# Bilinear pair kernel (raw Bass): one more product of tensor-engine lead over the reductions, and a reordered first-round prologue of loads and hi/lo splits

A Trainium2 kernel in raw Bass, reviewed for correctness before it was run.

## The reference

~~~python
import numpy as np
import jax
import jax.numpy as jnp
def _softmax(x, axis=-1):
    return jax.nn.softmax(x, axis=axis)
def _gelu(x):
    return jax.nn.gelu(x, approximate=True)
def _silu(x):
    return jax.nn.silu(x)
def _sigmoid(x):
    return jax.nn.sigmoid(x)
def _layernorm(x, axis=-1, eps=1e-05):
    m = jnp.mean(x, axis=axis, keepdims=True)
    v = jnp.var(x, axis=axis, keepdims=True)
    return (x - m) / jnp.sqrt(v + eps)
def _scatter_add(tgt, idx, src, axis=0):
    return tgt.at[idx].add(src)
def _segment_sum(src, seg, n):
    return jax.ops.segment_sum(src, seg, n)
kernel_name = 'mk_rec_standalone_d1_rec_r8_6602d1'
def setup_inputs(seed: int=0):
    np.random.seed(seed)
    _w = jnp.asarray
    def _rec_inputs():
        import jax
        import jax.numpy as jnp
        _rk = jax.random.key(seed)
        r_x = 7.22013e-05 + 1.00017 * jax.random.normal(jax.random.fold_in(_rk, 1), (2048, 32, 64), jnp.float32)
        return r_x
    r_x = _rec_inputs()
    def _L0_rec_setup():
        import jax, jax.numpy as jnp
        import numpy as np
        key = jax.random.key(seed)
        k1, k2 = jax.random.split(key)
        B, F, D = (512, 32, 64)
        P = F * (F - 1) // 2
        x = jax.random.normal(k1, (B, F, D), dtype=jnp.float32)
        W = jax.random.normal(k2, (P, D, D), dtype=jnp.float32) * (1.0 / np.sqrt(D))
        return {'x': x, 'W': W}
    _L0_rec_all = _L0_rec_setup()
    _L0_rec_in = {k: v for k, v in _L0_rec_all.items() if k in ('W',)}
    del _L0_rec_all
    return {'r_x': r_x, 'L0_rec_W': _L0_rec_in['W']}
def reference(r_x, L0_rec_W):
    import jax
    import jax.numpy as jnp
    def _L0_rec_ref(x, W):
        import jax, jax.numpy as jnp
        import numpy as np
        F = x.shape[1]
        idx_i, idx_j = np.triu_indices(F, k=1)
        xi = x[:, idx_i, :]
        xj = x[:, idx_j, :]
        left = jnp.einsum('bpd,pde->bpe', xi, W)
        out = jnp.sum(left * xj, axis=-1)
        return out
    y = _L0_rec_ref(r_x, L0_rec_W)
    return y
_drawn_inputs = setup_inputs
def setup_inputs(seed=0):
    import zlib
    import numpy as np
    out = dict(_drawn_inputs(seed))
    spreads = {}
    factors = {}
    for name, (base, spread) in spreads.items():
        noise = np.random.default_rng([zlib.crc32(name.encode()), seed]).standard_normal(out[name].shape)
        drawn = base * np.exp(spread * noise) if base else spread * noise
        out[name] = jnp.asarray(drawn.astype(out[name].dtype))
    for name, factor in factors.items():
        out[name] = (out[name] * factor).astype(out[name].dtype)
    return out
~~~

## The kernel before

This version passed the check below.

~~~python
from contextlib import ExitStack
import numpy as np
import concourse.bass as bass
from concourse import mybir
F32 = mybir.dt.float32
F32R = mybir.dt.float32r
ALU = mybir.AluOpType
BATCH, FIELDS, DIM = 2048, 32, 64
PAIRS = FIELDS * (FIELDS - 1) // 2
P = 128
COLS = 512
HALVES = 2
TILE = HALVES * COLS
TILES = BATCH // TILE
CHUNKS = FIELDS // 2
ROUNDS = CHUNKS // 2
STEPS = CHUNKS
GROUP = 4
GROUPS = STEPS // GROUP
GCOLS = GROUP * 2 * P
BATCHES = GROUPS * HALVES
RSTEPS = STEPS * HALVES
ALL_ROUNDS = TILES * ROUNDS
UNITS = 4
FIRST_UNITS = 2
RING = 2 * GROUP
BUFFERS = 3
OUT_ROWS = 4 * 2 * (2 * STEPS // 4)
def left_age(s):
    before = [x % BUFFERS for x in range(RSTEPS)] + [x % BUFFERS for x in range(s)]
    return next(d for d in range(1, RSTEPS) if before[len(before) - d] == s % BUFFERS)
def round_blocks(u):
    found = []
    for n in range(STEPS - 1):
        t = u + n + 1
        a, c = (u, t) if t < CHUNKS else (CHUNKS - 1 - u, 2 * CHUNKS - 1 - t)
        found += [(2 * a + b, [2 * c, 2 * c + 1]) for b in range(2)]
    return found + [(2 * a + 1, [2 * a]) for a in (u, CHUNKS - 1 - u)]
def bilinear_kernel(nc, xT, w, out):
    x_chunks = xT.rearrange("(c p) b -> p c b", p=P)
    with ExitStack() as ctx:
        def sb(name, shape, dt=F32):
            return ctx.enter_context(nc.sbuf_tensor(name, shape, dt))
        def sem(name):
            return ctx.enter_context(nc.semaphore(name))
        x_nat = sb("x_nat", [P, CHUNKS, TILE])
        x_raw = sb("x_raw", [P, 2, TILE])
        x_split = sb("x_split", [P, 2 * UNITS, TILE], F32R)
        w_raw = sb("w_raw", [P, 2, GCOLS])
        w_hi = sb("w_hi", [P, 2, GCOLS], F32R)
        w_lo = sb("w_lo", [P, 2, GCOLS], F32R)
        prod = sb("prod", [P, RING, 2, COLS])
        out_rows = sb("out_rows", [P, HALVES, COLS])
        ones = sb("ones", [P, 62])
        left = ctx.enter_context(nc.psum_tensor("left", [P, BUFFERS, 2, COLS], F32))
        sums = ctx.enter_context(nc.psum_tensor("sums", [P, HALVES, COLS], F32))
        nat_in = [sem(f"nat_in{c}") for c in range(CHUNKS)]
        x_in = [sem(f"x_in{k}") for k in range(2)]
        w_in = [sem(f"w_in{k}") for k in range(2)]
        ones_zero = sem("ones_zero")
        ones_ready = sem("ones_ready")
        x_hi = sem("x_hi")
        x_first = sem("x_first")
        x_ready = sem("x_ready")
        w_hi_done = sem("w_hi_done")
        w_ready = sem("w_ready")
        left_ready = sem("left_ready")
        prod_ready = sem("prod_ready")
        summed = sem("summed")
        rows_out = sem("rows_out")
        stored = sem("stored")
        block = ctx.enter_context(nc.Block())
        def second(u, n):
            return (u + (n + 1)) // CHUNKS if n >= STEPS // 2 else 0
        @block.sync
        def _(sp):
            def load_w(u, g):
                slot, src = g % 2, w[GROUPS * u + g]
                for half in range(2):
                    sp.dma_start(w_raw[64 * half:64 * half + 64, slot, :], src).then_inc(w_in[slot], 16)
            def load_x(tile, u, k):
                field = 2 * u + k if k < 2 else 2 * (CHUNKS - 1) + (k - 2) - 2 * u
                for half in range(2):
                    sp.dma_start(x_raw[64 * half:64 * half + 64, k % 2, :],
                                 xT[bass.ds(field * DIM, DIM), tile * TILE:(tile + 1) * TILE]
                                 ).then_inc(x_in[k % 2], 16)
            def load_nat(tile, c):
                sp.dma_start(x_nat[:, c, :], x_chunks[:, c, tile * TILE:(tile + 1) * TILE]
                             ).then_inc(nat_in[c], 16)
            def loads(tile, u, nat=()):
                rnd = tile * ROUNDS + u
                ends = isinstance(u, int) and u == ROUNDS - 1
                then = (tile + 1, 0) if ends else (tile, u + 1)
                for g in range(GROUPS):
                    if not (isinstance(rnd, int) and GROUPS * rnd + g < 2):
                        sp.wait_ge(w_ready, GROUPS * rnd + g - 1)
                    load_w(u, g)
                    if g == 2 and nat:
                        sp.wait_ge(prod_ready, RSTEPS * rnd)
                        for nat_tile, c in nat:
                            load_nat(nat_tile, c)
                    if then[0] < TILES:
                        sp.wait_ge(x_ready, UNITS * (rnd + 1) + g - 1 - FIRST_UNITS)
                        load_x(*then, g)
            load_x(0, 0, 0)
            load_w(0, 0)
            load_x(0, 0, 1)
            for c in range(1, 5):
                load_nat(0, c)
            load_w(0, 1)
            for k in (2, 3):
                sp.wait_ge(x_first, k - 1)
                load_x(0, 0, k)
            for c in (*range(5, CHUNKS), 0):
                load_nat(0, c)
            for g in range(GROUPS):
                if g >= 2:
                    sp.wait_ge(w_ready, g - 1)
                    load_w(0, g)
                sp.wait_ge(x_ready, UNITS + g - 1 - FIRST_UNITS)
                load_x(0, 1, g)
            for tile in range(TILES):
                more = tile < TILES - 1
                if tile > 0:
                    loads(tile, 0, nat=[(tile, c) for c in range(ROUNDS - 1, CHUNKS)])
                for u in range(1, ROUNDS):
                    loads(tile, u, nat=[(tile + 1, u - 1)] if more else [])
        @block.scalar
        def _(act):
            def w_high(rnd, g):
                act.wait_ge(w_in[g % 2], 32 * (2 * rnd + g // 2 + 1))
                act.copy(w_hi[:, g % 2, :], w_raw[:, g % 2, :]).then_inc(w_hi_done, 1)
            def x_high(rnd, k):
                act.wait_ge(x_in[k % 2], 32 * (2 * rnd + k // 2 + 1))
                act.copy(x_split[:, UNITS * (rnd % 2) + k, :], x_raw[:, k % 2, :]).then_inc(x_hi, 1)
            def rows_from_psum(rnd):
                act.wait_ge(summed, BATCHES * rnd)
                for h in range(HALVES):
                    act.copy(out_rows[:, h, :], sums[:, h, :]).then_inc(rows_out, 1)
            def store_rows(rnd):
                act.wait_ge(rows_out, HALVES * rnd)
                for c in range(4):
                    act.dma_start(out[rnd - 1, 16 * c:16 * c + 16, :, :],
                                  out_rows[32 * c:32 * c + 16, :, :]).then_inc(stored, 16)
            def split(rnd, more=True):
                act.wait_ge(left_ready, RSTEPS * rnd - 8)
                w_high(rnd, 0)
                act.wait_ge(left_ready, RSTEPS * rnd)
                w_high(rnd, 1)
                if more:
                    x_high(rnd + 1, 0)
                rows_from_psum(rnd)
                act.wait_ge(left_ready, RSTEPS * rnd + 8)
                w_high(rnd, 2)
                store_rows(rnd)
                if more:
                    x_high(rnd + 1, 1)
                    x_high(rnd + 1, 2)
                act.wait_ge(left_ready, RSTEPS * rnd + 16)
                w_high(rnd, 3)
                if more:
                    x_high(rnd + 1, 3)
                act.wait_ge(stored, 64 * rnd)
            x_high(0, 0)
            w_high(0, 0)
            x_high(0, 1)
            w_high(0, 1)
            x_high(0, 2)
            x_high(0, 3)
            x_high(1, 0)
            act.wait_ge(left_ready, 8)
            w_high(0, 2)
            x_high(1, 1)
            x_high(1, 2)
            act.wait_ge(left_ready, 16)
            w_high(0, 3)
            x_high(1, 3)
            with act.Fori(1, ALL_ROUNDS - 1) as rnd:
                split(rnd)
            split(ALL_ROUNDS - 1, more=False)
            rows_from_psum(ALL_ROUNDS)
            store_rows(ALL_ROUNDS)
            act.wait_ge(stored, 64 * ALL_ROUNDS)
        @block.gpsimd
        def _(pool):
            def w_low(rnd, g, fields=None):
                if fields is not None:
                    pool.wait_ge(x_ready, fields)
                pool.wait_ge(w_hi_done, GROUPS * rnd + g + 1)
                pool.tensor_tensor(w_lo[:, g % 2, :], w_raw[:, g % 2, :], w_hi[:, g % 2, :].bitcast(F32),
                                   ALU.subtract).then_inc(w_ready, 1)
            def x_low(rnd, k, groups=None):
                if groups is not None:
                    pool.wait_ge(w_ready, groups)
                slot = UNITS * (rnd % 2) + k
                pool.wait_ge(x_hi, UNITS * rnd + k + 1)
                pool.tensor_tensor(x_split[64:128, slot, :], x_raw[64:128, k % 2, :],
                                   x_split[64:128, slot, :].bitcast(F32), ALU.subtract).then_inc(x_ready, 1)
            def split(rnd):
                fields, groups = UNITS * (rnd + 1) - FIRST_UNITS, GROUPS * rnd
                w_low(rnd, 0, fields=fields)
                w_low(rnd, 1)
                x_low(rnd + 1, 0, groups=groups + 2)
                w_low(rnd, 2, fields=fields + 1)
                x_low(rnd + 1, 1, groups=groups + 3)
                x_low(rnd + 1, 2)
                w_low(rnd, 3, fields=fields + 3)
                x_low(rnd + 1, 3, groups=groups + 4)
            w_low(0, 0)
            w_low(0, 1)
            x_low(0, 2, groups=2)
            x_low(0, 3)
            x_low(1, 0)
            w_low(0, 2, fields=3)
            x_low(1, 1, groups=3)
            x_low(1, 2)
            w_low(0, 3, fields=5)
            x_low(1, 3, groups=4)
            with pool.Fori(1, ALL_ROUNDS - 1) as rnd:
                split(rnd)
            w_low(ALL_ROUNDS - 1, 0, fields=UNITS * ALL_ROUNDS - FIRST_UNITS)
            for g in range(1, GROUPS):
                w_low(ALL_ROUNDS - 1, g)
        @block.vector
        def _(dve):
            dve.memset(ones[:, :], 0.0).then_inc(ones_zero, 1)
            dve.wait_ge(ones_zero, 1)
            dve.memset(ones[0:64, 30:31], 1.0)
            dve.memset(ones[64:128, 31:32], 1.0).then_inc(ones_ready, 1)
            for k in range(FIRST_UNITS):
                dve.wait_ge(x_hi, k + 1)
                dve.tensor_tensor(x_split[64:128, k, :], x_raw[64:128, k % 2, :],
                                  x_split[64:128, k, :].bitcast(F32), ALU.subtract).then_inc(x_first, 1)
            def multiply(tile, u, q, k):
                rnd = tile * ROUNDS + u
                g, h = q // HALVES, q % HALVES
                n, s = GROUP * g + k, GROUP * q + k
                cols = slice(h * COLS, (h + 1) * COLS)
                to, frm = prod[:, GROUP * (q % 2) + k], left[:, s % BUFFERS]
                if isinstance(u, int) and u == 0:
                    for c in ((n + 1,) if n < STEPS - 1 else (0, CHUNKS - 1)):
                        dve.wait_ge(nat_in[c], 16 * (tile + 1))
                if k == 0 and not (isinstance(rnd, int) and rnd == 0 and q < 2):
                    dve.wait_ge(summed, BATCHES * rnd + q - 1)
                dve.wait_ge(left_ready, RSTEPS * rnd + s + 1)
                if n == STEPS - 1:
                    for b, c in enumerate((u, CHUNKS - 1 - u)):
                        last = dve.tensor_tensor(to[:, b:b + 1, :], frm[:, b:b + 1, :],
                                                 x_nat[:, bass.ds(c, 1), cols], ALU.mult)
                else:
                    t = u + (n + 1)
                    if n >= STEPS // 2:
                        t = (t + second(u, n) * (2 * CHUNKS - 1 - 2 * t)) % CHUNKS
                    last = dve.tensor_tensor(to, frm, x_nat[:, bass.ds(t, 1), cols].broadcast_to((P, 2, COLS)),
                                             ALU.mult)
                last.then_inc(prod_ready, 1)
            def whole_round(tile, u):
                for q in range(BATCHES):
                    for k in range(GROUP):
                        multiply(tile, u, q, k)
            for tile in range(TILES):
                whole_round(tile, 0)
                with dve.Fori(1, ROUNDS) as u:
                    whole_round(tile, u)
        @block.tensor
        def _(pe):
            def product(rnd, u, s, first=False):
                q, k = s // GROUP, s % GROUP
                g, h = q // HALVES, q % HALVES
                n = GROUP * g + k
                if k == 0 and h == 0:
                    pe.wait_ge(w_ready, GROUPS * rnd + g + 1)
                if first and s == 0:
                    pe.wait_ge(x_first, FIRST_UNITS)
                elif s == 0:
                    pe.wait_ge(x_ready, UNITS * rnd + 2 - FIRST_UNITS)
                if n == STEPS // 2 and h == 0:
                    pe.wait_ge(x_ready, UNITS * (rnd + 1) - FIRST_UNITS)
                if not (first and s < BUFFERS):
                    pe.wait_ge(prod_ready, RSTEPS * rnd + s - left_age(s) + 1)
                for b in range(2):
                    unit = UNITS * (rnd % 2) + (1 + 2 * b if n == STEPS - 1 else 2 * second(u, n) + b)
                    slot, col = g % 2, (2 * k + b) * P
                    to, x_i = left[:, s % BUFFERS, b, :], x_split[:, unit, h * COLS:(h + 1) * COLS]
                    pe.matmul(to, w_hi[:, slot, col:col + P], x_i, start=True, stop=False)
                    last = pe.matmul(to, w_lo[:, slot, col:col + P], x_i, start=False, stop=True)
                last.then_inc(left_ready, 1)
            def reduce(rnd, q, first=False):
                pe.wait_ge(prod_ready, RSTEPS * rnd + GROUP * (q + 1))
                if q < HALVES and not first:
                    pe.wait_ge(rows_out, HALVES * (rnd - 1) + q + 1)
                for j in range(2 * GROUP):
                    row, m = 32 * (j % 4), 2 * (q // HALVES) + j // 4
                    last = pe.matmul(sums[row:row + 32, q % HALVES, :], ones[:, 30 - 2 * m:62 - 2 * m],
                                     prod[:, GROUP * (q % 2) + j // 2, j % 2, :],
                                     start=(m == 0), stop=(m == 2 * GROUPS - 1))
                last.then_inc(summed, 1)
            def whole_round(rnd, u, first=False, final=False):
                for q in range(BATCHES):
                    for s in range(GROUP * q + 2, GROUP * q + 6):
                        if s < RSTEPS:
                            product(rnd, u, s, first)
                        elif not final:
                            product(rnd + 1, 0, s - RSTEPS)
                    reduce(rnd, q, first)
            pe.wait_ge(ones_ready, 1)
            product(0, 0, 0, first=True)
            product(0, 0, 1, first=True)
            whole_round(0, 0, first=True)
            with pe.Fori(1, ALL_ROUNDS - 1) as rnd:
                whole_round(rnd, rnd % ROUNDS)
            whole_round(ALL_ROUNDS - 1, ROUNDS - 1, final=True)
def kernel(r_x, L0_rec_W):
    import concourse.bacc as bacc
    from concourse.bass_utils import run_bass_kernel_spmd
    x = np.asarray(r_x)
    W = np.asarray(L0_rec_W)
    xT = np.ascontiguousarray(x.transpose(1, 2, 0).reshape(FIELDS * DIM, BATCH))
    pair_of = {(int(i), int(j)): p for p, (i, j) in enumerate(zip(*np.triu_indices(FIELDS, k=1)))}
    w = np.zeros((ROUNDS, GROUPS, DIM, 2 * GROUP, 2, DIM), W.dtype)
    place = np.zeros(PAIRS, np.int64)
    for r in range(ROUNDS):
        for k, (i, js) in enumerate(round_blocks(r)):
            for h, j in enumerate(js):
                p = pair_of[min(i, j), max(i, j)]
                w[r, k // (2 * GROUP), :, k % (2 * GROUP), h, :] = W[p] if i < j else W[p].T
                place[p] = r * OUT_ROWS + 16 * (k % 4) + 2 * (k // 4) + h
    w = w.reshape(ROUNDS * GROUPS, DIM, GCOLS)
    nc = bacc.Bacc("TRN2", target_bir_lowering=False, num_devices=1)
    xT_dram = nc.dram_tensor("xT_dram", xT.shape, F32, kind="ExternalInput").ap()
    w_dram = nc.dram_tensor("w_dram", w.shape, F32, kind="ExternalInput").ap()
    out_dram = nc.dram_tensor("out_dram", (ALL_ROUNDS, OUT_ROWS, HALVES, COLS), F32, kind="ExternalOutput").ap()
    bilinear_kernel(nc, xT_dram, w_dram, out_dram)
    r = run_bass_kernel_spmd(nc, [{"xT_dram": xT, "w_dram": w}], core_ids=[0])
    got = np.asarray(r.results[0]["out_dram"]).reshape(TILES, ROUNDS * OUT_ROWS, TILE)
    return np.ascontiguousarray(got[:, place, :].transpose(0, 2, 1).reshape(BATCH, PAIRS))
~~~

## The change

The tensor engine now runs `LEAD = BUFFERS` (three) products ahead of the ones-matrix reduction instead of two, so that all three `left` buffers are filled before a reduction holds up the queue. The first round's prologue is reordered to match consumption: the natural-layout chunks arrive group by group, interleaved with the weight groups and the last two x units of round 0. Round 1's x units are loaded and split only after all four weight groups of round 0. The steady-state loops of the sync, scalar, GpSimd and vector engines stay as they were.

~~~diff
--- before.py
+++ after.py
@@ -24,8 +24,9 @@
 UNITS = 4
 FIRST_UNITS = 2
 RING = 2 * GROUP
 BUFFERS = 3
+LEAD = BUFFERS
 OUT_ROWS = 4 * 2 * (2 * STEPS // 4)
 def left_age(s):
     before = [x % BUFFERS for x in range(RSTEPS)] + [x % BUFFERS for x in range(s)]
     return next(d for d in range(1, RSTEPS) if before[len(before) - d] == s % BUFFERS)
@@ -104,22 +105,21 @@
                         load_x(*then, g)
             load_x(0, 0, 0)
             load_w(0, 0)
             load_x(0, 0, 1)
-            for c in range(1, 5):
-                load_nat(0, c)
-            load_w(0, 1)
-            for k in (2, 3):
-                sp.wait_ge(x_first, k - 1)
-                load_x(0, 0, k)
-            for c in (*range(5, CHUNKS), 0):
-                load_nat(0, c)
             for g in range(GROUPS):
-                if g >= 2:
-                    sp.wait_ge(w_ready, g - 1)
-                    load_w(0, g)
-                sp.wait_ge(x_ready, UNITS + g - 1 - FIRST_UNITS)
-                load_x(0, 1, g)
+                for n in range(GROUP * g, GROUP * g + GROUP):
+                    load_nat(0, (n + 1) % CHUNKS)
+                if g + 1 < GROUPS:
+                    if g >= 1:
+                        sp.wait_ge(w_ready, g)
+                    load_w(0, g + 1)
+                if g < 2:
+                    sp.wait_ge(x_first, g + 1)
+                    load_x(0, 0, 2 + g)
+            for k in range(UNITS):
+                sp.wait_ge(x_ready, UNITS + k - 1 - FIRST_UNITS)
+                load_x(0, 1, k)
             for tile in range(TILES):
                 more = tile < TILES - 1
                 if tile > 0:
                     loads(tile, 0, nat=[(tile, c) for c in range(ROUNDS - 1, CHUNKS)])
@@ -166,16 +166,13 @@
             x_high(0, 1)
             w_high(0, 1)
             x_high(0, 2)
             x_high(0, 3)
-            x_high(1, 0)
-            act.wait_ge(left_ready, 8)
-            w_high(0, 2)
-            x_high(1, 1)
-            x_high(1, 2)
-            act.wait_ge(left_ready, 16)
-            w_high(0, 3)
-            x_high(1, 3)
+            for g in (2, 3):
+                act.wait_ge(left_ready, 8 * (g - 1))
+                w_high(0, g)
+            for k in range(UNITS):
+                x_high(1, k)
             with act.Fori(1, ALL_ROUNDS - 1) as rnd:
                 split(rnd)
             split(ALL_ROUNDS - 1, more=False)
             rows_from_psum(ALL_ROUNDS)
@@ -209,14 +206,13 @@
             w_low(0, 0)
             w_low(0, 1)
             x_low(0, 2, groups=2)
             x_low(0, 3)
-            x_low(1, 0)
-            w_low(0, 2, fields=3)
-            x_low(1, 1, groups=3)
-            x_low(1, 2)
-            w_low(0, 3, fields=5)
-            x_low(1, 3, groups=4)
+            w_low(0, 2, fields=2)
+            w_low(0, 3)
+            x_low(1, 0, groups=4)
+            for k in range(1, UNITS):
+                x_low(1, k)
             with pool.Fori(1, ALL_ROUNDS - 1) as rnd:
                 split(rnd)
             w_low(ALL_ROUNDS - 1, 0, fields=UNITS * ALL_ROUNDS - FIRST_UNITS)
             for g in range(1, GROUPS):
@@ -296,17 +292,17 @@
                                      start=(m == 0), stop=(m == 2 * GROUPS - 1))
                 last.then_inc(summed, 1)
             def whole_round(rnd, u, first=False, final=False):
                 for q in range(BATCHES):
-                    for s in range(GROUP * q + 2, GROUP * q + 6):
+                    for s in range(GROUP * q + LEAD, GROUP * (q + 1) + LEAD):
                         if s < RSTEPS:
                             product(rnd, u, s, first)
                         elif not final:
                             product(rnd + 1, 0, s - RSTEPS)
                     reduce(rnd, q, first)
             pe.wait_ge(ones_ready, 1)
-            product(0, 0, 0, first=True)
-            product(0, 0, 1, first=True)
+            for s in range(LEAD):
+                product(0, 0, s, first=True)
             whole_round(0, 0, first=True)
             with pe.Fori(1, ALL_ROUNDS - 1) as rnd:
                 whole_round(rnd, rnd % ROUNDS)
             whole_round(ALL_ROUNDS - 1, ROUNDS - 1, final=True)
~~~

## The check

The check is the build for the chip, then a run in the instruction-level simulator with its race detector on. The run must end, and the outputs must be finite and agree with the reference within bounds. The ways it can end:

A. it passes
B. a data race: two accesses to the same memory (SBUF, PSUM or DRAM) that nothing orders, a PSUM bank conflict among them
C. a semaphore race: a wait that different increments can meet, or an increment or clear that is not ordered with a wait and can change what the wait sees
D. deadlock or hang: instructions wait on each other for ever, whether the build finds the cycle, the simulator stops, or the run times out
E. NaN or inf turns up in an output or on the way
F. wrong values: finite, but they differ from the reference by more than the check allows
G. a read of memory that was never written or still holds another tile's data, or an access out of bounds
H. the build refuses the kernel: no space, an operand or instruction that the hardware rules do not allow, or a check of the builder such as low-precision accumulation
I. the chip stops the program with an error

## The review, before the run

**Tensor-engine order (least trusted place).** Products 0..2 are issued first. Batch q then issues s = 4q+3..4q+6 and `reduce(q)`. Batch 7 issues 31 and then steps 0, 1, 2 of the next round. Every step of every round is issued once. The final round skips s ≥ 32, and Fori trip 14 has already issued steps 0..2 of round 15.

**Deadlock between product, multiply and reduce.**
- Product 4q+6 waits for `prod_ready` ≥ 32·rnd+4q+4, so multiplies up to 4q+3 must be done.
- Those multiplies wait for `summed` ≥ 8·rnd+q−1, which is reduce q−2 and sits earlier in the tensor queue.
- At the wrap, 32 mod 3 = 2, so `left_age` is 2, 2, 5 for steps 0, 1, 2. The waits are 32r+31, 32r+32 and 32r+30.
- Multiply 31 needs only reduces 0..5 of its round, so `reduce(rnd, 7)` behind these products is not part of a cycle.

**`left` buffers.** The new early product (rnd+1, step 2) writes buffer 2. Step 29 read that buffer last, and the wait for 32r+30 covers multiply 29. In round 0, `first and s < BUFFERS` skips the wait for three untouched buffers only.

**`prod` ring and `sums`.** The ring is guarded by `summed`. `reduce` for q < 2 waits for `rows_out`. LEAD affects neither. `rows_from_psum(r)` needs reduce (r−1, 7), which needs products (r, 0..2) and therefore `w_ready` ≥ 4r+1. The scalar engine has already issued `w_high(r, 0)` by then.

**Prologue, `w_raw`, `w_hi` and `w_lo`.**
- `load_w(0, 2)` waits for `w_ready` ≥ 1 and `load_w(0, 3)` for ≥ 2. Each time that is the last reader of the slot.
- `w_high(0, 2)` and `w_high(0, 3)` wait for `left_ready` ≥ 8 and ≥ 16, which cover all products of groups 0 and 1.
- `w_lo` is written behind `w_hi_done`, so it inherits this order.

**Prologue, `x_raw`.**
- `load_x(0, 0, 2)` and `load_x(0, 0, 3)` wait for `x_first` ≥ 1 and ≥ 2.
- `load_x(0, 1, k)` waits for `x_ready` ≥ k+1. GpSimd increments in the order (0,2), (0,3), (1,0), (1,1), so each wait names the previous reader of that slot.
- Each reload is issued after the earlier `x_in` or `w_in` value was consumed, so no two loads of one slot share a semaphore in flight.

**GpSimd counts.** `fields=2` follows two x increments and `groups=4` follows four w increments. On loop entry rnd = 1 needs `x_ready` ≥ 6, and (0,2), (0,3), (1,0..3) make six. None of these waits for a future increment of its own queue.

**Prologue liveness.**
- The sync queue's waits up to `load_w(0, 3)` need only w groups 0 and 1 and x units 0 and 1, all loaded earlier.
- `left_ready` ≥ 8 requires reduce 0, hence chunks 1..4. `left_ready` ≥ 16 requires reduce 2, hence chunks 5..8. Both sets are issued before any wait that could depend on them.
- Chunks 9..15 and 0 follow before the round-1 x loads.
- The scalar engine's `x_high(1, 0)` comes after `w_high(0, 3)`. GpSimd's `x_low(1, 0)` comes after `w_low(0, 3)`. The two orders agree.
- `x_high(1, 2)` needs `load_x(0, 1, 2)`, then `x_ready` ≥ 3, then `x_low(1, 0)`, which is already reachable.
- Product (1, 0) needs `w_ready` ≥ 5 and `x_ready` ≥ 4, and neither depends on `reduce(0, 7)`.

**`x_split`.** Round 1 uses fresh slots 4..7. `x_high(2, 0)` comes after `left_ready` ≥ 32. Round 0 reads unit 3 only at n = 15, behind the wait for `x_ready` ≥ 2 at n = 8, and it does not read unit 2.

**`x_nat`.** `(n + 1) % CHUNKS` covers 1..15 and 0 once each, matching the `nat_in[c]` waits. The tile-1 reloads are unchanged.

**Build and numerics.** There are no new shapes, banks or operands. `left` takes six banks and `sums` two. The hi/lo arithmetic is the same. The early step-2 product has n = 2, so `second` is 0 and passing u = 0 is right.

Chances: A 0.94, B 0.015, C 0.01, D 0.02, E 0.002, F 0.006, G 0.003, H 0.003, I 0.001.

Forecast: A

## The result

The version passed the check.

## Which parts matter

Each of these was run through the same check:

- the change without its part at lines 108 to 121 (from `for c in range(1, 5):`) of the kernel before: deadlocked ("DeadlockException: Deadlock detected! / simulate(): machine quiescent with 12 timeline(s) still parked — deadlock: /   core 0 I-2168: parked on SemWait { wait: SyncWait { sync_type: semaphore, id: 126, ant_name: Some("w_ready"), wait_mode: sem_ge_imm, wait_value: Some(4), wait_reg: None }, receive_overhead_ns: 12 }")
- the change without its part at lines 170 to 177 (from `x_high(1, 0)`) of the kernel before: deadlocked ("DeadlockException: Deadlock detected! / simulate(): machine quiescent with 8 timeline(s) still parked — deadlock: /   core 0 I-2168: parked on SemWait { wait: SyncWait { sync_type: semaphore, id: 126, ant_name: Some("w_ready"), wait_mode: sem_ge_imm, wait_value: Some(4), wait_reg: None }, receive_overhead_ns: 12 }")

## Why

**The first-round prologue.** The two runs with a part left out decide this place. Each restored one engine's old order while the other engines kept the new one, and each deadlocked. With GpSimd's new order, which puts `w_low(0, 3)` ahead of `x_low(1, 0)`, the sync and scalar queues must put round 0's weight group 3 ahead of unit 2 of round 1, and the new orders do.

*Sync part left out.* In code order:
- Sync's old loop at g = 2 issues `load_w(0, g)`, then waits for `x_ready` ≥ 4+2−1−2 = 3. `load_w(0, 3)` comes only at g = 3.
- Scalar's `w_high(0, 3)` needs that load.
- GpSimd's `w_low(0, 3)` needs `w_hi_done` ≥ 4, and it stands before `x_low(1, 0, groups=4)`.

`x_low(1, 0)` makes the third `x_ready` increment, after (0,2) and (0,3). Sync therefore waits for GpSimd, GpSimd for scalar, and scalar for a load behind sync's own wait.

*Scalar part left out.* In code order:
- Sync's new order has issued all four weight groups. `load_x(0, 1, 2)` waits for `x_ready` ≥ 3.
- Scalar's old order puts `x_high(1, 2)` before `w_high(0, 3)`. It waits for `x_in[0]` ≥ 32·(2+1+1) = 128, which needs `load_x(0, 1, 2)`.
- GpSimd has `w_low(0, 3)` before `x_low(1, 0)`.

Scalar waits for sync, sync for `x_low(1, 0)`, and GpSimd for the `w_high` behind scalar's wait.

The one parked wait printed, `w_ready` with value 4, is the same in both runs. By the code it is the tensor engine at s = 24 (g = 3), where `pe.wait_ge(w_ready, GROUPS * rnd + g + 1)` asks for 4. Sync's wait for 4 in the second group of `loads(0, 1)` and GpSimd's in `x_low(1, 0, groups=4)` are not reached. The tool names no engine, so this is an inference. That wait is a victim of the cycle and not part of it.

**Why the full change is free of it.** The new sync order issues `load_w(0, 3)` after `sp.wait_ge(w_ready, g)` with g = 2, which needs only groups 0 and 1. `w_high(0, 3)` needs that load and `left_ready` ≥ 16, so `w_low(0, 3)` runs. `x_high(1, 0)` and `x_low(1, 0)` follow, and `load_x(0, 1, 2)` is released.

**`x_raw` reuse.** `sp.wait_ge(x_ready, UNITS + k - 1 - FIRST_UNITS)` gives 1, 2, 3, 4 for k = 0..3. GpSimd increments for (0,2), (0,3), (1,0), (1,1), so each value names the slot's last reader. A wait one lower would allow an overwrite during a read (not run).

**The longer lead.** Product 4q+6 waits for `prod_ready` ≥ 32·rnd+4q+4. Those multiplies need at most reduce q−2, which is earlier in the tensor queue. By the same count, a lead of 8 would issue product 4q+11 before reduce q. That product needs multiply 4q+8, which waits for reduce q: a cycle (not run). At the wrap, next-round step 2 takes buffer 2, last used by step 29. `left_age` is 5, and the wait 32·rnd+30 covers it.

`last.then_inc(left_ready, 1)` sits on the last of four matmuls. The Trainium skill, "TensorE: Matmul & The Clock Gate", says that matmuls complete in program order, so that one increment covers all four.

**Not settled.** No run leaves out the GpSimd part or the lead. By hand, GpSimd's old order with the other new parts shows no cycle (not run). No run shows a gain in time.

## On a chip

The check ran in the simulator, and no run on a chip is shown, so neither the rounding of the float32r hi/lo products on silicon nor any speed gain is settled. The Trainium skill, "PSUM — Partial Sum Buffer", says that the chip does not arbitrate collisions in a bank and quadrant; the protection rests on the code's `prod_ready`, `left_ready`, `summed` and `rows_out` waits.

## The review in hindsight

The forecast was right. The deciding step was the liveness trace of the prologue: "`x_high(1, 2)` needs `load_x(0, 1, 2)`, then `x_ready` ≥ 3, then `x_low(1, 0)`, which is already reachable", together with "The two orders agree". Both runs with a part left out break exactly that chain. In one, the load of group 3 falls behind the `x_ready` ≥ 3 wait. In the other, `w_high(0, 3)` falls behind `x_high(1, 2)`.

The review ranked the tensor-engine order as the least trusted place. The runs shown put the tight coupling in the prologue, across three queues. The lead has slack by count: product 4q+6 stays clear of the reduce behind it, and by hand a lead of 8 is the first to close that cycle. By these runs the ranking looks off, with no run that tests the lead, though the prologue was still worked through and closed by lines.

## What to carry to other kernels

When a change moves work in several engines' instruction streams, trace each semaphore chain it touches through all the queues and check whether they put the shared items in orders that close no cycle. Here either of two engines left in its old order was enough to deadlock. For each wait, find the increment that meets it and read what stands in front of that increment in its own queue. The parked wait that a deadlock message prints may belong to an engine that is only starved, so follow it to the queues that hold each other.
